# A change to a kernel

A Trainium2 kernel in raw Bass. Each change is traced through the code before it is run; then its result is given, and at the end why.

## The inputs

From the reference program:

~~~python
kernel_name = 'mk_early_fusion_embed_d1_tok_img768_r4_804004'
~~~

The reference program's inputs, by name, type and shape:

~~~text
x: float32 [64, 3, 64, 64]
x_txt: int32 [64, 77]
mask_BS_i1_0: int32 [64, 77]
pos_BS: int32 [64, 77]
mask_BS_i0_1: int32 [64, 77]
itok_BS_0_3: int32 [64, 77]
itok_BS_0_9: int32 [64, 77]
L0_tok_W: float32 [192, 768]
L0_tok_b: float32 [192]
L0_txt_W_word: float32 [30522, 192]
L0_txt_W_type: float32 [2, 192]
L0_txt_W_pos: float32 [128, 192]
L0_txt_W_match_ent: float32 [2, 192]
L0_txt_W_sf_ent: float32 [4, 192]
L0_txt_W_match_tok: float32 [2, 192]
L0_txt_W_sf_tok: float32 [4, 192]
L0_txt_W_etype: float32 [10, 192]
L0_txt_W_atype_ent: float32 [2, 192]
L0_txt_W_amatch: float32 [4, 192]
L0_txt_ln_gamma: float32 [192]
L0_txt_ln_beta: float32 [192]
L0_attn_w_qkv: float32 [192, 768]
L0_attn_temp: float32 [12, 1]
L0_attn_w_out: float32 [768, 192]
L0_attn_b_out: float32 [192]
L0_ffn_P: float32 [8, 192, 16]
L0_ffn_C: float32 [8, 64, 16]
L0_ffn_W1: float32 [8, 64, 16, 32]
L0_ffn_b1: float32 [8, 64, 32]
L0_ffn_W2: float32 [8, 64, 32, 16]
L0_ffn_b2: float32 [8, 64, 16]
L0_ffn_G1: float32 [128, 64]
L0_ffn_g1b: float32 [64]
L0_ffn_G2: float32 [64, 192]
L0_ffn_g2b: float32 [192]
~~~

## The kernel

This version passes the check below. Parts that the changes do not touch are left out, as marked.

~~~python
from contextlib import ExitStack
import numpy as np
import concourse.bass as bass
from concourse import mybir
from concourse.alu_op_type import AluOpType as ALU
ACT = mybir.ActivationFunctionType
AX = mybir.AxisListType
F32 = mybir.dt.float32
BF16 = mybir.dt.bfloat16
I32 = mybir.dt.int32
B = 64
NI, NT = 16, 77
N = NI + NT
TOK = B * N
D = 192
# ... lines 16 to 18 left out
JJ = 11
# ... lines 20 to 24 left out
CH = INNER // 128
UB = 4
UT = UB * N
ST = 124
SUB = UT // ST
UNITS = B // UB
S, R, M, H, G = 8, 16, 64, 32, 64
E = S * M
# ... lines 33 to 35 left out
EB, KH = M // 16, H // 8
PAIRS = S // 2
BLOCKS = 2 * EB
# ... lines 39 to 70 left out
def wait(eng, sem, value):
    if isinstance(value, int) and value <= 0:
        return
    eng.wait_ge(sem, value)
def dve_gated(tile, duo, piece=1):
    before = sum(d < duo for d in DVE_DUOS)
# ... lines 77 to 79 left out
    before = sum(1 if d in POOL_DUOS else 2 for d in range(duo))
# ... lines 81 to 100 left out
def build(nc, t):
    with ExitStack() as ctx:
        def sem(name):
            return ctx.enter_context(nc.semaphore(name))
        def sb(name, shape, dt=F32):
            return ctx.enter_context(nc.sbuf_tensor(name, shape, dt))
        h0 = nc.dram_tensor("h0_scratch", (TOK, D), F32, kind="Internal").ap()
        h1d = nc.dram_tensor("h1_scratch", (TOK, D), F32, kind="Internal").ap()
        zq = nc.dram_tensor("z_parts", (3, S * R, TOK), BF16, kind="Internal").ap()
        bq = nc.dram_tensor("bias_codes", (S * R, TOK), F32, kind="Internal").ap()
        gq = nc.dram_tensor("gates", (E, TOK), F32, kind="Internal").ap()
        rq = nc.dram_tensor("gate_scales", (S, TOK), F32, kind="Internal").ap()
        ident = sb("ident", [128, 128])
        w1s = sb("w1_stack", [ZROWS, E * H], BF16)
        w2p = sb("w2_pad", [128, S * 16, 32])
# ... lines 116 to 120 left out
        class Carver:
            def __init__(self, start=0, end=ARENA):
                self.at, self.end = start, end
            def __call__(self, rows, shape, dt=F32):
                words = int(np.prod(shape)) * (2 if dt == BF16 else 4)
                words = -(-words // 4)
                ap = arena[0:rows, self.at:self.at + words]
# ... lines 128 to 146 left out
        w2f = cr(128, [EB, S, KH * R])
# ... lines 148 to 150 left out
        wpos = c1(128, [D])
        wsmall = c1(128, [D])
        rowidx = c1(SMALL, [1])
        iota_i = c1(128, [1], I32)
        iota_f = c1(128, [1])
        widx = c1(TT, [JJ * 4], I32)
        pos_ids = c1(128, [B * NT], I32)
        small_ids = c1(SMALL, [B * NT], I32)
        word_even = c1(TT, [2, 4, D])
        ohp = c1(128, [2, 4, TT])
        ohs = c1(128, [2, 4, TT])
        emb = c1(TT, [2, 4 * D])
        tst = c1(TT, [4, 6])
        tmv = c1(TT, [4, 2])
        tve = c1(TT, [4])
        trs = c1(TT, [4])
        tneg = c1(TT, [4])
        mhalf = c1(TT, [4])
        tgam = c1(TT, [D])
        tbet = c1(TT, [D])
        tout = c1(TT, [2, 4, D])
        img = c1(128, [2, D])
        b1f = c1(32, [EB, 128])
        b2f = c1(128, [PAIRS, R])
        cl = Carver(LATE)
        w1h = cl(128, [3, 2048], BF16)
        b1h = cl(32, [3, 512], BF16)
        wq = cl(DH2, [2, INNER])
        wout = cl(128, [CH, D])
        cl_weights_end = cl.at
        bout = cl(ST, [D])
        tempc = cl(128, [1])
        maskh = cl(128, [CH, HEADS])
        headsel = cl(128, [CH, 128])
        pz = cl(DH2, [2, 128])
        cbd = cl(128, [E])
        cw = Carver(cl.at)
        word_odd = cw(TT, [2, 4, D])
        c2 = Carver(0, LATE)
        wv = c2(128, [CH, UT])
        wsq = c2(128, [CH, UT])
        wpi = c2(128, [CH, UT])
        attended_end = c2.at
        st, mv, ve, nm, nb, rs, xn, xT = {}, {}, {}, {}, {}, {}, {}, {}
        def norm_tiles(k):
            st[k] = c2(ST, [SUB, 6])
            mv[k] = c2(ST, [SUB, 2])
            ve[k] = c2(ST, [SUB])
            nm[k] = c2(ST, [SUB])
            nb[k] = c2(ST, [SUB])
# ... lines 201 to 207 stand in the diff
        w2pi = c2(128, [CH, UT])
        n2 = c2(128, [CH, UB])
        n2m = c2(128, [CH, UB])
        inv = c2(128, [CH, UB])
        lsel = c2(128, [UB, CH, 32])
        lg = c2(128, [N])
        nmax = c2(128, [1])
        pe_ = c2(128, [N])
        psm = c2(128, [1])
        prc = c2(128, [1])
        pix = c2(128, [N + 1])
        pss = c2(128, [1])
        pse = c2(128, [1])
        rsc = c2(128, [CH, UB])
        dots = c2(128, [CH, UB])
        dsc = c2(128, [CH, UB])
        dmi = c2(128, [CH, UB])
        natt = c2(128, [CH, UB])
        attention_end = c2.at
        mh2 = c2(ST, [SUB])
        norm_tiles("G")
        h1 = c2(ST, [SUB, D])
        zf = c2(128, [UT])
        zr = c2(128, [UT])
        zh = c2(128, [3, UT], BF16)
        sc = c2(ST, [SUB, S, M + 8])
        v8 = c2(ST, [SUB, S, 8])
        v4 = c2(ST, [SUB, S, 8])
        mr = c2(ST, [SUB, S, M + 8])
        sd = c2(ST, [SUB, E])
        se = c2(ST, [SUB, E])
        gu = c2(ST, [SUB, E])
        vd = c2(ST, [SUB, S, 4])
        vx = c2(ST, [SUB, S, 4])
# ... lines 242 to 247 stand in the diff
        c3 = Carver()
        gst = c3(128, [2, PAIRS, TN])
        zst = c3(ZROWS, [2, PAIRS, TN], BF16)
        assert c3.at <= attended_end
        hid = c3(128, [2, 2, TN])
        code = c3(128, [TN])
        y1 = c3(G + 1, [TN])
        biased = c3(128, [TN])
        space0 = c3(128, [PAIRS, TN])
        assert c3.at <= attention_end
        bias_t = c3(128, [TN])
        scale_t = c3(128, [TN])
        h1t = c3(ST, [TSUB, D])
        outt = c3(ST, [2, TSUB, D])
        late_spaces = [c3(128, [PAIRS, TN]) for _ in range(SPACES - EARLY_SPACES)]
        assert c3.at <= LATE
        cg = Carver(ct.at, cl_weights_end)
        space1, space2 = cg(128, [PAIRS, TN]), cg(128, [PAIRS, TN])
        ce = Carver(cl.at)
        space3 = ce(128, [PAIRS, TN])
        spaces = [space0, space1, space2, space3] + late_spaces
        assert len(spaces) == SPACES
        s_w = sem("weights_loaded")
        s_w1f, s_w2f, s_b2f = sem("w1_raw_loaded"), sem("w2_raw_loaded"), sem("b2_raw_loaded")
        s_const = sem("pool_constants")
        s_cstd = sem("dve_constants")
        s_zero = sem("constants_zeroed")
        s_wc, s_ws = sem("w1_cast_to_part"), sem("w1_rest_taken")
        s_bc = sem("b2_placed")
        s_w2c = sem("w2_placed")
        s_stack = sem("w1_stack_written")
        s_xt = sem("patches_loaded")
        s_tf, s_tl, s_gb = sem("first_text_loaded"), sem("text_ids_loaded"), sem("gamma_beta_loaded")
        s_pad = sem("padding_zeroed")
        s_ix = sem("word_ids_loaded")
        s_tneg, s_xm = sem("means_negated"), sem("mean_taken_off")
        s_word = [sem(f"words_gathered{q}") for q in range(4)]
        s_oh, s_tps, s_emb, s_tst = sem("onehots_made"), sem("table_rows_summed"), sem("emb_summed"), sem("text_stats")
        s_tmv, s_tve, s_trs, s_tn = sem("text_moments"), sem("text_var_eps"), sem("text_rstd"), sem("text_normed")
        s_tmul, s_to = sem("text_scaled"), sem("text_ready")
        s_todma = [sem("text_stored0"), sem("text_stored1")]
        s_ips, s_iev = sem("image_summed"), sem("image_copied")
        s_idma = [sem("image_stored0"), sem("image_stored1")]
# ... lines 291 to 297 stand in the diff
        s_nb = {k: sem(f"mean_term_{k}") for k in "AG"}
        s_rs = {k: sem(f"rstd_{k}") for k in "AG"}
        s_nmean = {k: sem(f"mean_negated_{k}") for k in "AG"}
        s_xn = {k: sem(f"normed_{k}") for k in "AG"}
        s_tp = {k: sem(f"transposed_{k}") for k in "AG"}
        s_xt_ = {k: sem(f"xT_copied_{k}") for k in "AG"}
        s_wp = sem("w_product")
        s_wv, s_wsq = sem("w_copied"), sem("w_squared")
        s_nm, s_inv, s_L = sem("norms_floored"), sem("norms_inverted"), sem("head_weights")
        s_lg, s_lt, s_lm, s_pe = sem("logits"), sem("logits_tempered"), sem("logits_max"), sem("logits_exp")
        s_pr, s_pi, s_ps, s_pse, s_pix = (sem("pi_recip"), sem("pi_made"), sem("pi_sum"), sem("pi_sum_eps"),
                                          sem("pi_complete"))
        s_pb = sem("pi_spread")
        s_wpi, s_rsc = sem("w_pi"), sem("pi_scale_copied")
        s_w2pi = sem("w2_pi")
        s_dt, s_ds, s_dm, s_na = sem("dots_summed"), sem("dots_scaled"), sem("dots_negated"), sem("neg_attn")
        s_o, s_hp, s_h1, s_h1d = sem("attended"), sem("out_product"), sem("h1_ready"), sem("h1_stored")
        s_z, s_zf, s_z1, s_zr, s_z2, s_z3, s_zd = (sem("z_product"), sem("z_copied"), sem("z_part1"), sem("z_rest"),
                                                   sem("z_part2"), sem("z_part3"), sem("z_stored"))
        s_sp, s_sc, s_v8, s_v4, s_mr = (sem("scores"), sem("scores_copied"), sem("top8"), sem("top4"),
                                        sem("chosen_marked"))
        s_sd, s_se, s_gu, s_gs, s_gr = (sem("scores_shifted"), sem("scores_exp"), sem("gates_raw"),
                                        sem("top4_summed"), sem("gate_scales_made"))
        s_vd, s_vx = sem("top4_shifted"), sem("top4_exp")
        s_rp, s_rt, s_rd = sem("gate_scales_transposed"), sem("gate_scales_copied"), sem("gate_scales_stored")
        s_gt, s_gc, s_gd = sem("gates_transposed"), sem("gates_copied"), sem("gates_stored")
        s_gl = [sem(f"gates_loaded{q}") for q in range(2)]
        s_zl = [sem(f"codes_loaded{q}") for q in range(2)]
        s_ones = sem("one_rows_set")
        s_hp1, s_hid = sem("hidden_product"), sem("hidden_gelu")
        s_gat, s_pg = sem("hidden_gated"), sem("hidden_gated_by_pool")
        s_code = sem("chunk_decoded")
        s_f1, s_y1, s_f2, s_out = sem("g1_product"), sem("g1_gelu"), sem("g2_product"), sem("out_added")
        s_h1l, s_od = sem("h1_loaded"), [sem("out_stored0"), sem("out_stored1")]
        def wait_apart(eng, *waits):
            held = [(sm, v if isinstance(v, int) else eng.to_reg(v)) for sm, v in waits]
            if any(not isinstance(v, int) for _, v in held):
                eng.wait_ge(s_const, 1)
            for sm, v in held:
                wait(eng, sm, v)
        def duo_banks(duo):
            low = bank_of((duo, 0))
            assert duo not in WRAPS
            return ring[:, low:low + 2, 0:TN]
        def duo_bank(duo, k):
            return ring[:, bank_of((duo, k)), 0:TN]
        def gt_bank(s):
            return banks[s]
        def chunk(s, hb, k):
            return (s * KH + k) * EB + hb
        h0_b = h0.rearrange("(b n) d -> b n d", b=B)
        h0_u = h0.rearrange("(u s p) d -> u p s d", s=SUB, p=ST)
# ... lines 350 to 356 left out
        def units_first(ap, e):
            return ap.rearrange("p (e k m h) -> p e k h m", e=EB, k=KH, m=16)[:, e]
        def stacked(ap, e):
            return ap.rearrange("p (k h e m) -> p e k h m", e=EB, k=KH, m=16)[:, e]
        def word(jj):
            return (word_even, word_odd)[jj % 2][:, jj // 2 % 2]
        def normed(rows=TT):
            return ring[0:rows, 4:6, 0:2 * D]
# ... lines 365 to 376 left out
            eng.wait_ge(s_w2c, 1)
        def has(u):
            return not isinstance(u, int) or 0 <= u < UNITS
        def stage2_over(eng):
            eng.wait_ge(s_stack, 16 * 9)
            wait(eng, s_h1d, 16 * UNITS)
            wait(eng, s_zd, 48 * UNITS)
            wait(eng, s_gd, 16 * UNITS)
            wait(eng, s_bd, 16 * UNITS)
            wait(eng, s_rd, 16 * UNITS)
        block = ctx.enter_context(nc.Block())
        @block.sync
        def _(sp):
            sp.dma_start(widx, t["word_ids"]).then_inc(s_ix, 16)
            sp.dma_start(rowidx, t["row_index"]).then_inc(s_tf, 16)
            early, late = slice(0, EARLY), slice(EARLY, B * NT)
            sp.dma_start(small_ids[:, early], t["small_ids"][:, early]).then_inc(s_tf, 16)
            sp.dma_start(pos_ids[:, early], t["pos_ids"][0:1, early].to_broadcast([128, EARLY])).then_inc(s_tf, 16)
            sp.dma_start(wpos, t["w_pos"]).then_inc(s_tf, 16)
            sp.wait_ge(s_pad, 1)
            sp.dma_start(wsmall[0:SMALL], t["w_small"]).then_inc(s_tf, 16)
            sp.dma_start(tgam, t["gamma"][0:1, :].to_broadcast([TT, D])).then_inc(s_gb, 16)
            sp.dma_start(tbet, t["beta"][0:1, :].to_broadcast([TT, D])).then_inc(s_gb, 16)
            sp.dma_start(small_ids[:, late], t["small_ids"][:, late]).then_inc(s_tl, 16)
            sp.dma_start(pos_ids[:, late],
                         t["pos_ids"][0:1, late].to_broadcast([128, B * NT - EARLY])).then_inc(s_tl, 16)
            sp.dma_start(wtok, t["tok_w"].rearrange("(c p) e -> p c e", p=128)).then_inc(s_xt, 16)
            sp.dma_start(tokb[0:1], t["tok_b"]).then_inc(s_xt, 16)
            sp.dma_start(xt, t["x"].rearrange("(c p) n -> p c n", p=128)).then_inc(s_xt, 16)
            for s in range(S):
                sp.dma_start(b1f[KH * s:KH * s + KH],
                             t["b1"][16 * s:16 * s + 16].rearrange("(e k) x -> k e x", e=EB)).then_inc(s_w1f, 16)
            sp.dma_start(b2f, t["b2"]).then_inc(s_b2f, 16)
            sp.dma_start(g1w[:], t["g1"]).then_inc(s_w, 16)
            sp.dma_start(g1b[:], t["g1b"]).then_inc(s_w, 16)
            sp.dma_start(g2w[0:G], t["g2"]).then_inc(s_w, 16)
            sp.dma_start(g2w[G:G + 1], t["g2b"]).then_inc(s_w, 16)
            for h in range(2):
                sp.dma_start(wq[:, h], t["w_qkv"][DH2 * h:DH2 * h + DH2]).then_inc(s_w2l, 16)
            sp.dma_start(wout, t["w_out"].rearrange("(c p) e -> p c e", p=128)).then_inc(s_w2l, 16)
            sp.dma_start(bout, t["b_out"][0:1, :].to_broadcast([ST, D])).then_inc(s_w2l, 16)
            for h in range(2):
                sp.dma_start(pz[:, h], t["pz"][DH2 * h:DH2 * h + DH2]).then_inc(s_w2l, 16)
            sp.wait_ge(s_zero, 1)
            for b in range(UB):
                sp.dma_start(tempc[32 * b:32 * b + HEADS], t["temp"]).then_inc(s_w2l, 16)
            for s in range(S):
                sp.dma_start(cbd[R * s:R * s + R, M * s:M * s + M], t["ct"][R * s:R * s + R]).then_inc(s_w2l, 16)
            def store_text(jj, par):
                wait_apart(sp, (s_to, jj + 1))
# ... lines 427 to 448 stand in the diff
            def store_h1(u):
                wait_apart(sp, (s_h1, 2 * (u + 1)))
                sp.dma_start(h1_u[u], h1).then_inc(s_h1d, 16)
            def store_codes(u):
                wait_apart(sp, (s_z3, u + 1))
                for p in range(3):
                    sp.dma_start(zq[p, :, bass.ds(u * UT, UT)], zh[:, p]).then_inc(s_zd, 16)
            def store_gates(u):
                wait_apart(sp, (s_gc, SUB * (u + 1)))
                sp.dma_start(gq_w[:, :, bass.ds(u * UT, UT)], gh).then_inc(s_gd, 16)
            def store_bias(u):
                wait_apart(sp, (s_bt, u + 1))
                sp.dma_start(bq[:, bass.ds(u * UT, UT)], bt).then_inc(s_bd, 16)
            def store_scales(u):
                wait_apart(sp, (s_rt, u + 1))
# ... lines 464 to 471 stand in the diff
                if has(u3):
# ... lines 473 to 478 stand in the diff
                    load_xr(n1)
            pass_sp(-2)
            stage1_over(sp)
            for i in range(-1, UNITS + 1):
                pass_sp(i)
            def load_codes(tile, half):
                for i in range(6):
                    sp.dma_start(zst[R * i:R * i + R, half],
                                 zq_r[ZP[i], half, :, :, bass.ds(tile * TN, TN)]).then_inc(s_zl[half], 16)
            def load_gates(tile, o):
                for h in range(2):
                    sp.dma_start(gst[64 * h:64 * h + 64, o],
                                 gq_r[o, :, :, bass.ds(tile * TN, TN)]).then_inc(s_gl[o], 16)
            sp.wait_ge(s_h1, 2 * UNITS)
            sp.wait_ge(s_zd, 48 * (UNITS - 2))
            sp.wait_ge(s_gd, 16 * (UNITS - 3))
            load_codes(0, 0)
            load_gates(0, 0)
            pass_sp(UNITS + 1)
            load_codes(0, 1)
            load_gates(0, 1)
            pass_sp(UNITS + 2)
            pass_sp(UNITS + 3)
            pass_sp(UNITS + 4)
            stage2_over(sp)
            def load_bias(tile):
                wait_apart(sp, (s_cb, tile))
                sp.dma_start(bias_t, bq[:, bass.ds(tile * TN, TN)]).then_inc(s_bl, 16)
                sp.dma_start(scale_t, rq[:, bass.ds(tile * TN, TN)].unsqueeze(1).to_broadcast([S, R, TN])).then_inc(s_bl, 16)
            def load_h1(tile):
                wait_apart(sp, (s_out, TSUB // 2 * tile))
                sp.dma_start(h1t, h1_t[tile]).then_inc(s_h1l, 16)
            def store_out(tile, par):
                wait_apart(sp, (s_out, TSUB // 2 * (tile + 1)))
                sp.dma_start(out_t[tile], outt[:, par]).then_inc(s_od[par], 16)
            load_h1(0)
            load_bias(0)
            for par in range(2):
                sp.sem_inc(s_od[par], 16)
            def refill(tile, o):
                wait_apart(sp, (s_hp1, 2 * DUOS * (tile - 1) + DUOS * (o + 1)))
                load_codes(tile, o)
                last = DUOS // 2 * (o + 1) - 1
                wait_apart(sp, (s_gat, dve_gated(tile - 1, last)), (s_pg, pool_gated(tile - 1, last)))
                load_gates(tile, o)
            refill(1, 0)
            refill(1, 1)
            for i in range(0, (TILES - 2) // 2):
                for k in range(2):
                    tile = 2 * i + 1 + k
# ... lines 529 to 540 left out
        def _(pool):
# ... lines 542 to 578 left out
            for jj in range(2, JJ):
                text_rstd(jj)
                if jj + 4 < JJ:
# ... lines 582 to 586 left out
            def rstd(k, u, eps):
                wait_apart(pool, (s_mv[k], u + 1), (s_xn[k], u))
# ... lines 589 to 603 left out
            def shift(u, s):
                pool.wait_ge(s_v8, SUB * u + s + 1)
                wait(pool, s_se, SUB * (u - 1) + s + 1)
                p_.tensor_tensor(sd[:, s].rearrange("p (a b) -> p a b", a=S), sc[:, s, :, 0:M],
                                 v8[:, s, :, 0:1].to_broadcast([ST, S, M]), ALU.subtract).then_inc(s_sd, 1)
# ... lines 609 to 617 left out
            def residual_biased(u):
                pool.wait_ge(s_xr, 16 * (u + 1))
                wait(pool, s_h1, 2 * u)
                p_.tensor_tensor(xb, xr, bout.unsqueeze(1).to_broadcast([ST, SUB, D]), ALU.add).then_inc(s_xb, 1)
            def pass_pool(i):
                n2, u0, u1, u2 = i + 2, i, i - 1, i - 2
# ... lines 624 to 633 left out
                if has(n2):
                    rstd("A", n2, EPS_LN)
                if has(u0):
                    residual_biased(u0)
# ... lines 638 to 642 left out
                if has(n2):
                    mean_term("A", n2)
# ... lines 645 to 655 left out
            pool.wait_ge(s_w2l, 16 * (6 + UB + S))
# ... lines 657 to 660 left out
            pool.wait_ge(s_sd, SUB * UNITS)
            p_.memset(y1[G:G + 1], 1.0).then_inc(s_ones, 1)
            def gate_duo(tile, duo):
                quad, block, k, j = parts(duo)
                if duo == first_pool[block // EB]:
                    pool.wait_ge(s_gl[block // EB], 32 * (tile + 1))
                if tile == 0 and duo == min(d for d in POOL_DUOS if d >= FIRST_LATE):
                    stage2_over(pool)
                if first_of_quad(duo, POOL_DUOS):
                    wait(pool, s_code, QUADS * tile + quad - SPACES + 1)
                pool.wait_ge(s_hid, banks_gelu(tile, duo))
                p_.tensor_tensor(spaces[quad % SPACES][:, j:j + 2], hid[:, POOL_DUOS.index(duo) % 2],
                                 gst[:, block // EB, j:j + 2], ALU.mult).then_inc(s_pg, 1)
            def scale_code(tile):
                pool.wait_ge(s_ba, tile + 1)
                p_.tensor_tensor(code, biased, scale_t, ALU.mult).then_inc(s_cb, 1)
            first_pool = [min(d for d in POOL_DUOS if d >= DUOS // 2 * o) for o in range(2)]
            def pool_tile(tile, first):
                for duo in POOL_DUOS:
                    gate_duo(tile, duo)
                    if duo == BIAS_AFTER and not first:
                        scale_code(tile - 1)
            pool_tile(0, True)
            for tile in range(1, TILES):
                pool_tile(tile, False)
            scale_code(TILES - 1)
        @block.scalar
        def _(act):
            a_ = nc.scalar
            def image(k):
                act.wait_ge(s_ips, k + 1)
                wait(act, s_idma[k % 2], 16 * (k // 2))
                a_.copy(img[:, k % 2], banks[2 + k % 2][:, 0:D]).then_inc(s_iev, 1)
                act.wait_ge(s_iev, k + 1)
                act.dma_start(h0_b[8 * k:8 * k + 8, 0:NI, :], img[:, k % 2]).then_inc(s_idma[k % 2], 16)
            def mean_off(jj):
                act.wait_ge(s_tneg, jj + 1)
                wait(act, s_to, jj)
                for bb in range(4):
                    out = normed()[:, bb // 2, D * (bb % 2):D * (bb % 2) + D]
                    last = a_.activation(out, emb[:, jj % 2, D * bb:D * bb + D], ACT.Identity,
                                         bias=tneg[:, bb:bb + 1])
                last.then_inc(s_xm, 1)
            def b2_placed():
                for o in range(2):
                    rows = slice(64 * o, 64 * o + 64)
                    last = a_.copy(b2p[rows, :, 16 * o:16 * o + 16], b2f[rows])
                last.then_inc(s_bc, 1)
            def stack_part(i):
                act.dma_start(w1s[R * i:R * i + R].rearrange("r (s x) -> r s x", s=S),
# ... lines 711 to 718 stand in the diff
                if jj < 4:
                    image(2 * jj)
                    image(2 * jj + 1)
                if jj == 3:
                    act.wait_ge(s_ips, 8)
                    act.dma_start(w1f, t["w1"]).then_inc(s_w1f, 16)
                if jj == 7:
                    act.wait_ge(s_w1f, 16 * (S + 1))
                    for e in range(EB):
                        a_.copy(stacked(w1h[:, 0], e), units_first(w1f, e))
                    a_.copy(b1h[:, 0].rearrange("p (h x) -> p h x", h=8),
                            b1f.rearrange("p e (m h) -> p h (e m)", h=8)).then_inc(s_wc, 1)
                    act.wait_ge(s_b2f, 16)
                    act.wait_ge(s_zero, 1)
                    b2_placed()
                if jj == 10:
                    act.wait_ge(s_w2f, 16 * 2 * EB * EB)
                    w2v = w2f.rearrange("p g (j o) (k r) -> p g o j k r", o=2, r=R)
                    w2o = w2p[:].rearrange("p (j o k g) c -> p g o j k c", j=PAIRS, o=2, k=KH)
                    for g in range(EB):
                        for o in range(2):
                            last = a_.copy(w2o[:, g, o, :, :, 16 * o:16 * o + 16], w2v[:, g, o])
                    last.then_inc(s_w2c, 1)
                if jj == 9:
                    act.wait_ge(s_ws, 1)
                    a_.copy(w1h[:, 1], w1r)
                    a_.copy(b1h[:, 1], b1r).then_inc(s_wc, 1)
            stage1_over(act)
            def norm(k, u, src):
                act.wait_ge(s_rs[k], u + 1)
                act.wait_ge(s_nb[k], u + 1)
                wait(act, s_tp[k], u)
                for s in range(SUB):
                    last = a_.activation(xn[k][:, s], src[:, s], ACT.Identity, bias=nb[k][:, s:s + 1],
                                         scale=rs[k][:, s:s + 1])
                last.then_inc(s_xn[k], 1)
            def copy_xT(k, u):
                act.wait_ge(s_tp[k], u + 1)
                a_.copy(xT[k], ring[0:DH2, 4:6, 0:UT]).then_inc(s_xt_[k], 1)
            def w_copy(u, c):
                act.wait_ge(s_wp, CH * u + c + 1)
                wait(act, s_w2pi, CH * (u - 1) + c + 1)
                src = ring[:, c % 4, 0:UT]
                a_.copy(wv[:, c], src).then_inc(s_wv, 1)
                for b in range(UB):
                    last = a_.activation(wsq[:, c, N * b:N * b + N], src[:, N * b:N * b + N], ACT.Square,
                                         accum_out=n2[:, c, b:b + 1])
                last.then_inc(s_wsq, 1)
                if (u, c) in STACK_PARTS:
                    stack_part(STACK_PARTS[u, c])
# ... lines 769 to 775 left out
            def copy_scales(u):
                act.wait_ge(s_rp, u + 1)
                wait(act, s_rd, 16 * u)
                a_.copy(rt, banks[2][0:SUB * S, UT:UT + ST]).then_inc(s_rt, 1)
# ... lines 780 to 796 left out
            def logits_exp(u):
                act.wait_ge(s_lm, u + 1)
                a_.activation(pe_, lg, ACT.Exp, bias=nmax, accum_out=psm).then_inc(s_pe, 1)
            def scores_exp(u, s):
                act.wait_ge(s_sd, SUB * u + s + 1)
                wait(act, s_gu, SUB * (u - 1) + s + 1)
                a_.activation(se[:, s], sd[:, s], ACT.Exp).then_inc(s_se, 1)
            def top4_exp(u):
                act.wait_ge(s_vd, u + 1)
                wait(act, s_gs, u)
                a_.activation(vx, vd, ACT.Exp).then_inc(s_vx, 1)
                if u == UNITS - 1:
                    a_.activation(psm[0:1], psm[0:1], ACT.Gelu_apprx_tanh)
            def gates_copy(u, s):
                act.wait_ge(s_gt, SUB * u + s + 1)
                if s == 0:
                    if u == 0:
                        act.wait_ge(s_stack, 16 * 9)
                    wait(act, s_gd, 16 * u)
                    wait(act, s_bp, u)
                a_.copy(gh[:, :, ST * s:ST * s + ST],
                        gt_bank(s)[:, 0:4 * ST].rearrange("p (a b) -> p a b", a=4)).then_inc(s_gc, 1)
            def pass_act(i):
                n1, u0, u1, u2, u3, u4 = i + 1, i, i - 1, i - 2, i - 3, i - 4
                if has(u1):
                    w_copy(u1, 3)
                    w_copy(u1, 4)
                    w_copy(u1, 5)
                if has(u3):
                    z_copy(u3)
                    z_part1(u3)
                if has(u4):
                    top4_exp(u4)
                if has(u3):
                    scores_copy(u3, 0)
                    scores_copy(u3, 1)
                    z_part2(u3)
                    scores_exp(u3, 0)
                    scores_copy(u3, 2)
                if has(u1):
                    logits_exp(u1)
                if has(u4):
                    gates_copy(u4, 2)
                if has(u3):
                    scores_exp(u3, 1)
                    gates_copy(u3, 0)
                    gates_copy(u3, 1)
                if has(u4):
                    copy_bias(u4)
                if has(u2):
                    norm("G", u2, h1)
# ... lines 848 to 854 stand in the diff
                    copy_scales(u4)
                if has(u0):
                    w_copy(u0, 1)
                if has(u2):
                    copy_xT("G", u2)
                if has(u3):
                    scores_exp(u3, 2)
                if has(u0):
                    w_copy(u0, 2)
            for i in range(-1, UNITS + 4):
                pass_act(i)
            act.wait_ge(s_ones, 2)
            act.wait_ge(s_w, 64)
            def gelu(tile, duo):
                if duo in DVE_DUOS:
                    for k in range(2):
                        act.wait_ge(s_hp1, 2 * (DUOS * tile + duo) + k + 1)
                        product = duo_bank(duo, k)
                        a_.activation(product, product, ACT.Gelu_apprx_tanh).then_inc(s_hid, 1)
                    return
                act.wait_ge(s_hp1, 2 * (DUOS * tile + duo + 1))
                to_pool = hid[:, POOL_DUOS.index(duo) % 2]
                wait(act, s_pg, pool_gated(tile, duo) - 2)
                if duo in WRAPS:
                    for k in range(2):
                        product = duo_bank(duo, k)
                        last = a_.activation(to_pool[:, k], product, ACT.Gelu_apprx_tanh)
                    last.then_inc(s_hid, 1)
                else:
                    product = duo_banks(duo)
                    a_.activation(to_pool, product, ACT.Gelu_apprx_tanh).then_inc(s_hid, 1)
            def gelu_out(tile):
                act.wait_ge(s_f1, tile + 1)
                a_.activation(y1[0:G], ring[0:G, bank_of(("f1", 0)), 0:TN], ACT.Gelu_apprx_tanh,
                              bias=g1b[:]).then_inc(s_y1, 1)
            def tile_act(tile, first):
                for duo in range(DUOS):
                    gelu(tile, duo)
                    if not first:
                        if duo == OUT1_AT:
                            gelu_out(tile - 1)
            tile_act(0, True)
            for tile in range(1, TILES):
                tile_act(tile, False)
            gelu_out(TILES - 1)
        @block.vector
        def _(dve):
            v_ = nc.vector
            v_.memset(tokb, 0.0)
            v_.memset(wsmall, 0.0).then_inc(s_pad, 1)
            v_.memset(ohs, 0.0)
# ... lines 906 to 915 left out
            type_set(slice(0, EARLY))
# ... lines 917 to 942 left out
            def text_step(jj, par):
                old = not isinstance(jj, int) or jj > 0
                if not isinstance(jj, int) or 0 < jj < JJ - 1:
# ... lines 946 to 954 left out
                for bb in range(4):
                    last = v_.bn_stats(tst[:, bb], emb[:, par, D * bb:D * bb + D])
# ... lines 957 to 972 left out
            type_set(slice(EARLY, B * NT))
# ... lines 974 to 983 left out
            for e in range(EB):
# ... lines 985 to 999 left out
            dve.wait_ge(s_w2l, 16 * (6 + UB + S))
            def bn_stats(k, u, src):
                for s in range(SUB):
                    last = v_.bn_stats(st[k][:, s], src[:, s])
                last.then_inc(s_st[k], 1)
            def bn_aggr(k, u):
# ... lines 1006 to 1008 left out
                last.then_inc(s_mv[k], 1)
            def top8(u, s):
                n = SUB * u + s
                wait_apart(dve, (s_sc, n + 1), (s_sd, n - SUB + 1))
                for g in range(S):
# ... lines 1014 to 1018 left out
            def mark(u, s):
                wait_apart(dve, (s_v4, SUB * u + s + 1))
                for g in range(S):
                    last = v_.match_replace(mr[:, s, g], v4[:, s, g], sc[:, s, g], CHOSEN)
                last.then_inc(s_mr, 1)
            def raw(u, s):
# ... lines 1025 to 1028 left out
                v_.scalar_tensor_tensor(out=gu[:, s].rearrange("p (a b) -> p a b", a=S), in0=mr[:, s, :, 0:M],
                                        scalar=CHOSEN, in1=se[:, s].rearrange("p (a b) -> p a b", a=S),
                                        op0=ALU.is_equal, op1=ALU.mult).then_inc(s_gu, 1)
            def top4_shifted(u):
                dve.wait_ge(s_v8, SUB * (u + 1))
                wait(dve, s_vx, u)
                v_.tensor_tensor(vd, v8[:, :, :, 0:4], v8[:, :, :, 0:1].to_broadcast([ST, SUB, S, 4]),
# ... lines 1036 to 1059 left out
                v_.reciprocal(pix[:, N:N + 1], pse).then_inc(s_pix, 1)
            def w_pi(u, c):
                dve.wait_ge(s_pb, CH * u + (5 if c < 5 else 6))
                x = (N + 1) * (c % 5)
                pb = ring[:, 0:UB, x:x + N + 1]
                v_.tensor_tensor(wpi[:, c].rearrange("p (b n) -> p b n", b=UB),
                                 wv[:, c].rearrange("p (b n) -> p b n", b=UB), pb[:, :, 0:N],
                                 ALU.mult).then_inc(s_wpi, 1)
                v_.tensor_copy(rsc[:, c], pb[:, :, N]).then_inc(s_rsc, 1)
            def attn_dots(u, c):
                dve.wait_ge(s_w2pi, CH * u + c + 1)
                v_.tensor_reduce(dots[:, c], w2pi[:, c].rearrange("p (b n) -> p b n", b=UB), AX.X,
                                 ALU.add).then_inc(s_dt, 1)
            def dots_scaled(u):
                dve.wait_ge(s_dt, CH * (u + 1))
                dve.wait_ge(s_rsc, CH * (u + 1))
                v_.tensor_tensor(dsc, dots, rsc, ALU.mult).then_inc(s_ds, 1)
            def dots_negated(u):
                dve.wait_ge(s_ds, u + 1)
                v_.tensor_scalar(dmi, dsc, -1.0, -1.0, ALU.mult, ALU.add).then_inc(s_dm, 1)
            def neg_attn(u):
                dve.wait_ge(s_dm, u + 1)
                v_.reciprocal(natt, dmi).then_inc(s_na, 1)
            def norms_floored(u):
                dve.wait_ge(s_wsq, CH * (u + 1))
                v_.tensor_scalar(n2m, n2, 1e-24, None, ALU.max).then_inc(s_nm, 1)
            def norms_inverted(u):
                dve.wait_ge(s_nm, u + 1)
                v_.reciprocal(inv, n2m).then_inc(s_inv, 1)
            def head_weights(u):
                dve.wait_ge(s_inv, u + 1)
                v_.tensor_tensor(lsel[:, :, :, 0:HEADS], maskh.unsqueeze(1).to_broadcast([128, UB, CH, HEADS]),
                                 inv.rearrange("p c b -> p b c").unsqueeze(3).to_broadcast([128, UB, CH, HEADS]),
                                 ALU.mult).then_inc(s_L, 1)
            def logits_tempered(u):
                dve.wait_ge(s_lg, u + 1)
                v_.tensor_scalar(lg, banks[2][:, 0:N], tempc, None, ALU.mult).then_inc(s_lt, 1)
            def logits_max(u):
                dve.wait_ge(s_lt, u + 1)
                v_.tensor_reduce(nmax, lg, AX.X, ALU.max, negate=True).then_inc(s_lm, 1)
            def residual(u, half):
                dve.wait_ge(s_hp, 2 * u + half + 1)
                if half == 0:
                    dve.wait_ge(s_xb, u + 1)
                    wait(dve, s_h1d, 16 * u)
                    wait(dve, s_xn["G"], u)
                    v_.tensor_tensor(h1[:, 0:2], banks[3][0:ST, 0:2 * D].rearrange("p (a b) -> p a b", a=2),
                                     xb[:, 0:2], ALU.add).then_inc(s_h1, 1)
                else:
                    v_.tensor_tensor(h1[:, 2], banks[2][0:ST, 0:D], xb[:, 2], ALU.add).then_inc(s_h1, 1)
# ... lines 1110 to 1117 stand in the diff
            def pass_dve(i):
                n2, u0, u1, u2, u3 = i + 2, i, i - 1, i - 2, i - 3
                if has(u1):
                    dots_scaled(u1)
                if has(n2):
                    bn_stats_x0(n2)
                if has(u1):
                    dots_negated(u1)
                if has(u3):
                    top4(u3, 2)
                if has(u1):
                    neg_attn(u1)
                if has(u3):
                    mark(u3, 2)
                if has(u0):
                    norms_floored(u0)
                    norms_inverted(u0)
                if has(u3):
                    top4_shifted(u3)
                if has(u0):
                    head_weights(u0)
                if has(u3):
                    raw(u3, 2)
                    top4_summed(u3)
                if has(n2):
                    bn_aggr("A", n2)
                if has(u3):
                    scales_made(u3)
                if has(u2):
                    top8(u2, 0)
                if has(u0):
                    logits_tempered(u0)
                if has(u2):
                    top8(u2, 1)
                    top4(u2, 0)
                if has(u0):
                    logits_max(u0)
                if has(u2):
                    mark(u2, 0)
                if has(u0):
                    pi_recip(u0)
                if has(u2):
                    top4(u2, 1)
                if has(u0):
                    pi_made(u0)
                if has(u2):
                    raw(u2, 0)
                if has(u0):
                    pi_sum(u0)
                if has(u2):
# ... lines 1168 to 1199 left out
            def gate_duo(tile, duo):
                quad, block, k, j = parts(duo)
                if duo == first_dve[block // EB]:
                    dve.wait_ge(s_gl[block // EB], 32 * (tile + 1))
# ... lines 1204 to 1207 left out
                for p in range(2):
                    dve.wait_ge(s_hid, banks_gelu(tile, duo, p))
                    v_.tensor_tensor(spaces[quad % SPACES][:, j + p], duo_bank(duo, p),
                                     gst[:, block // EB, j + p], ALU.mult).then_inc(s_gat, 1)
# ... lines 1212 to 1246 left out
        def _(pe):
            t_ = nc.tensor
            def image(k):
# ... lines 1250 to 1253 left out
                t_.matmul(banks[2 + k % 2][:, 0:D], ones_row, tokb, start=False, stop=True).then_inc(s_ips, 1)
# ... lines 1255 to 1278 left out
            pe.wait_ge(s_w2l, 16 * (6 + UB + S))
            def transposes(k, u):
                pe.wait_ge(s_xn[k], u + 1)
                if k == "A":
                    wait(pe, s_gc, SUB * (u - 3) + 2)
                else:
                    pe.wait_ge(s_xt_["A"], min(u + 3, UNITS))
# ... lines 1286 to 1291 left out
            def w_product(u, c):
                if c == 0:
                    pe.wait_ge(s_xt_["A"], u + 1)
# ... lines 1295 to 1299 left out
                for h in range(2):
                    mm = t_.matmul(o, wq[:, h, 128 * c:128 * c + 128], xT["A"][:, h], start=(h == 0), stop=(h == 1))
# ... lines 1302 to 1308 left out
            def scales_transposed(u):
                pe.wait_ge(s_gr, u + 1)
                t_.transpose(banks[2][0:SUB * S, UT:UT + ST], gr.rearrange("p a b -> p (a b)"),
# ... lines 1312 to 1318 left out
            def scores(u, s):
# ... lines 1320 to 1323 left out
                for j in range(PAIRS):
                    rows = slice(32 * j, 32 * j + 32)
                    last = t_.matmul(ring[0:ST, j, 128 * s:128 * s + 128], zf[rows, ST * s:ST * s + ST],
                                     cbd[rows, 128 * j:128 * j + 128], start=True, stop=True)
# ... lines 1328 to 1339 left out
            def spread_pi(u, c):
# ... lines 1341 to 1347 left out
                for b in range(UB):
                    rows = slice(32 * b, 32 * b + 32)
                    last = t_.matmul(ring[:, b, x:x + N + 1], headsel[rows, c], pix[rows], start=True, stop=True)
# ... lines 1351 to 1375 left out
            def pass_pe(i):
# ... lines 1377 to 1393 left out
                if has(u0):
                    transposes("A", u0)
# ... lines 1396 to 1440 left out
            def hidden(tile, duo):
                quad, block, k, j = parts(duo)
                o, eb = divmod(block, EB)
# ... lines 1444 to 1453 left out
            def decode(tile, quad):
# ... lines 1455 to 1459 left out
                o, eb = divmod(block, EB)
# ... lines 1461 to 1503 left out
def kernel(**inputs):
# ... lines 1505 to 1514 left out
    rows = [a[n].shape[0] for n, _ in tables]
    arrays = {
# ... lines 1517 to 1521 left out
        "small_ids": np.concatenate([np.repeat(ids(i).reshape(1, -1), r, 0) for (_, i), r in zip(tables, rows)]),
        "row_index": np.concatenate([np.arange(r) for r in rows]).astype(np.float32).reshape(-1, 1),
# ... lines 1524 to 1536 left out
        "w2": a["L0_ffn_W2"].reshape(8, 4, 16, 4, 8, 16).transpose(2, 4, 0, 1, 3, 5).reshape(128, 2048),
# ... lines 1538 to 1553 left out
~~~

## The check

Each version is built for the chip and then run in the instruction-level simulator with its race detector on. The run must end, and the outputs must be finite and agree with the reference within bounds. A version can fail by a data race, a semaphore race, a deadlock, NaN or inf, wrong values, a read of memory that it has not written, or a refusal by the build. The simulator fills memory that was never written with NaN and refuses most reads of bytes that still belong to an earlier tile. The race detector takes semaphore waits and drains, with what follows from them, as order. Queue order serves between TensorE's matmuls and transposes, except in the row-tile case below; on another engine it does not order a compute instruction's write after an earlier compute instruction's read, whatever the distance. It also counts as data races, when nothing orders them, two engines on one PSUM bank and 32-partition quadrant, reads included; two matmuls from different row tiles of one tiling mode into one bank and quadrant; and two Pool instructions in which different Q7 cores both read or both write the same 16 partitions, the cores being counted from each operand's start partition. A wait on an engine's compute instruction covers its earlier compute instructions. Most reads of SBUF or PSUM bytes last written under another tensor's name are refused, padding included.

## Change 1, to the kernel above

~~~diff
--- before.py
+++ after.py
@@ -201,7 +201,6 @@
             rs[k] = c2(ST, [SUB])
             xn[k] = c2(ST, [SUB, D])
             xT[k] = c2(DH2, [2, UT])
-        x0 = c2(ST, [SUB, D])
         xr = c2(ST, [SUB, D])
         xb = c2(ST, [SUB, D])
         norm_tiles("A")
@@ -242,6 +241,7 @@
         gs = c2(ST, [SUB, S])
         gr = c2(ST, [SUB, S])
         rt = c2(SUB * S, [ST])
+        x0 = c2(ST, [2, SUB, D])
         ct = Carver(LATE, LATE + 3 * 1024 + 3 * 256)
         gh = ct(128, [4, UT])
         bt = ct(128, [UT])
@@ -291,7 +291,8 @@
         s_w2l = sem("attention_weights_loaded")
         s_c2 = sem("attention_constants")
         s_c2d = sem("attention_constants_dve")
-        s_x0, s_xr, s_xb = sem("x0_loaded"), sem("residual_loaded"), sem("residual_biased")
+        s_x0 = [sem(f"x0_loaded_{k}") for k in range(2)]
+        s_xr, s_xb = sem("residual_loaded"), sem("residual_biased")
         s_st = {k: sem(f"stats_{k}") for k in "AG"}
         s_mv = {k: sem(f"moments_{k}") for k in "AG"}
         s_ve = {k: sem(f"var_eps_{k}") for k in "AG"}
@@ -427,22 +428,12 @@
                 for bb in range(4):
                     dst = h0_b[16 * bb:16 * bb + 16, bass.ds(NI + 7 * jj, 7), :]
                     sp.dma_start(dst, tout[:, par, bb]).then_inc(s_todma[par], 16)
-            for jj in range(6):
+            for jj in range(JJ):
                 store_text(jj, jj % 2)
-            sp.wait_ge(s_ips, 8)
-            w2_from = t["w2"].rearrange("(m g a) (s e x) -> a e g m s x", m=16, a=2, s=S, e=EB)
-            for e in range(EB):
-                for a in range(2):
-                    for g in range(EB // 2):
-                        rows = slice(64 * a + 16 * e, 64 * a + 16 * e + 16)
-                        sp.dma_start(w2f[rows, 2 * g], w2_from[a, e, 2 * g]).then_inc(s_w2f, 16)
-                        sp.dma_start(w2f[rows, 2 * g + 1], w2_from[a, e, 2 * g + 1]).then_inc(s_w2f, 16)
-                store_text(6 + e, e % 2)
-            store_text(10, 0)
             stage1_stored(sp)
             def load_x0(u):
-                wait_apart(sp, (s_xn["A"], u))
-                sp.dma_start(x0, h0_u[u]).then_inc(s_x0, 16)
+                wait_apart(sp, (s_xn["A"], u - 1))
+                sp.dma_start(x0[:, u % 2], h0_u[u]).then_inc(s_x0[u % 2], 16)
             def load_xr(u):
                 wait_apart(sp, (s_xb, u))
                 sp.dma_start(xr, h0_u[u]).then_inc(s_xr, 16)
@@ -464,8 +455,6 @@
                 sp.dma_start(rq_u[u], rt).then_inc(s_rd, 16)
             def pass_sp(i):
                 n2, n1, u1, u2, u3, u4 = i + 2, i + 1, i - 1, i - 2, i - 3, i - 4
-                if has(n2):
-                    load_x0(n2)
                 if has(u4):
                     store_bias(u4)
                     store_scales(u4)
@@ -473,6 +462,8 @@
                     store_gates(u3)
                 if has(u2):
                     store_codes(u2)
+                if has(n2):
+                    load_x0(n2)
                 if has(u1):
                     store_h1(u1)
                 if has(n1):
@@ -711,8 +702,16 @@
                               w1h[:, WP[i]]).then_inc(s_stack, 16)
             def stack_bias(p):
                 act.dma_start(w1s[6 * R + p:6 * R + p + 1], b1h[:, p]).then_inc(s_stack, 16)
+            w2_from = t["w2"].rearrange("(m g a) (s e x) -> a e g m s x", m=16, a=2, s=S, e=EB)
+            def load_w2(e):
+                for a in range(2):
+                    for g in range(EB):
+                        rows = slice(64 * a + 16 * e, 64 * a + 16 * e + 16)
+                        act.dma_start(w2f[rows, g], w2_from[a, e, g]).then_inc(s_w2f, 16)
             for jj in range(JJ):
                 mean_off(jj)
+                if jj in (4, 5, 6, 8):
+                    load_w2((4, 5, 6, 8).index(jj))
                 if jj >= 8:
                     act.wait_ge(s_wc, 1)
                     stack_part((0, 3, 5)[jj - 8])
@@ -848,7 +847,7 @@
                 if has(u0):
                     copy_xT("A", u0)
                 if has(n1):
-                    norm("A", n1, x0)
+                    norm("A", n1, x0[:, n1 % 2])
                 if has(u0):
                     w_copy(u0, 0)
                 if has(u4):
@@ -1110,8 +1109,9 @@
                     if u == UNITS - 1:
                         v_.memset(zst[96:ZROWS], 1.0).then_inc(s_ones, 1)
             def bn_stats_x0(u):
-                dve.wait_ge(s_x0, 16 * (u + 1))
-                bn_stats("A", u, x0)
+                dve.wait_ge(s_x0[u % 2], 16 * (u // 2 + 1))
+                wait(dve, s_mv["A"], u)
+                bn_stats("A", u, x0[:, u % 2])
             def bn_stats_h1(u):
                 dve.wait_ge(s_h1, 2 * (u + 1))
                 bn_stats("G", u, h1)
~~~

### Trace

**Step 1. The hunks.**
- Layout: single `x0` leaves the slot before `xr`. A pair `x0 [2, SUB, D]` goes after `rt`, so everything from `xr` to `rt` moves down by 2304 bytes.
- Semaphores: `s_x0` becomes a list of two.
- SP, stage 1: the w2 loads go away with their `s_ips` wait, and the text stores become one loop over `JJ`.
- `load_x0`: waits for `s_xn["A"] >= u - 1`, writes half `u % 2` and increments `s_x0[u % 2]`.
- `pass_sp`: `load_x0(n2)` moves from first place to after `store_codes(u2)`.
- ACT: gains `load_w2(e)` at jj 4, 5, 6 and 8. `norm("A", n1, ...)` reads `x0[:, n1 % 2]`.
- DVE: `bn_stats_x0` waits on the half's semaphore and on `s_mv["A"] >= u`.

**Step 2. Space and overlays.** `wv`, `wsq` and `wpi` are 3 × 8928 = 26784 bytes, which is `attended_end`. With `xr` and `xb` (4608), norm tiles (5424), `w2pi` (8928), norms (288), `lsel` (3072), logits and pi (1140) and five 96-byte tiles (480), `attention_end` is 50724. Does `c3` still fit below it? `TSUB` is not printed. With 4 × 124 = 496 columns, `space0` ends at 45632, which fits. The pair adds 2304 bytes net at the tail; `LATE` and the carver's check are left out, so that bound cannot be formed. The first half of `x0` is loaded after `stage1_stored(sp)` and before `stage1_over(sp)`, and its new slot may lie over late stage-1 tiles whose base is not printed. This stays open, with no visible fault.

**Step 3. The w2 loads.** Four calls × 2 × 4 = 32 DMAs give 512, which equals `16 * 2 * EB * EB` with EB = 4. The removed `sp.wait_ge(s_ips, 8)` has a counterpart: ACT runs `act.wait_ge(s_ips, 8)` at jj == 3, before the first load at jj == 4. The last load is issued at jj == 8, and ACT waits `s_w2f` at jj == 10. The operands keep their shape: 16 partitions by S by 64. The text stores keep their parities: the old `6 + e, e % 2` equals `jj % 2`, and 10 uses half 0. This hunk is sound.

**Step 4. The half buffers.** Unit 2 reuses half 0 after `s_xn["A"] >= 1`, when ACT has finished `norm("A", 0)`. Unit 15 waits for 14, so unit 13 is done. The counts match: unit 0 needs 16 on half 0, unit 5 needs 48 on half 1 (units 1, 3, 5), unit 15 needs 128. The load of u + 2 comes after the use of u, so one semaphore never has two such DMAs in flight.

**Step 5. Statistics.** `st["A"]` used to be protected by the single buffer. Now `wait(dve, s_mv["A"], u)` puts the previous aggregation before the overwrite. Is `mv["A"]` protected too? For i >= 0, `norms_floored(i)` waits `s_wsq >= CH * (i + 1)`, reached by `w_copy(i, 5)` in ACT pass i + 1, after `norm("A", i + 1)`. Pass -1 lacks this wait, so `bn_aggr("A", 1)` depends on its own wait, which is among the lines left out. Not decided.

**Step 6. The moved `load_x0`.** The new order on SP in pass i is `store_bias(i-4)`, `store_scales(i-4)`, `store_gates(i-3)`, `store_codes(i-2)`, `load_x0(i+2)`. Can those waits be met before x0(i+2) exists? Passes -2 to 1 contain none of these stores before the load, so none of them can hold the loads of units 0 to 3. Pass 2 first runs `store_codes(0)`, which waits `s_z3 >= 1`, then loads x0(4). ACT does `z_copy(u3)` for unit 0 in its pass 3. Whether that needs DVE work behind `bn_stats_x0(4)` passes through PE lines left out, so pass 3 is the clearer case.

**Step 7. SP pass 3.** `has(u3)` holds with u3 = 0. `store_gates(0)` runs `wait_apart(sp, (s_gc, SUB * (u + 1)))`, that is `s_gc >= 3`. Only after it comes `load_x0(5)`.

Who brings `s_gc` to 3? In ACT pass 3, `gates_copy(u3, 0)` and `gates_copy(u3, 1)` give 2. The third is `gates_copy(u4, 2)` with u4 = 0, in ACT pass 4.

Earlier in ACT pass 4 stands `top4_exp(u4)`, which has `act.wait_ge(s_vd, u + 1)`, so `s_vd >= 1`.

**Step 8. Who brings `s_vd` to 1.** It is `top4_shifted(u3)` on DVE with u3 = 0, hence DVE pass 3. In `pass_dve` the order is `dots_scaled(u1)`, then `bn_stats_x0(n2)`, then later `top4(u3, 2)`, `mark(u3, 2)` and `top4_shifted(u3)`. At i = 3, n2 = 5, so DVE first stops at `dve.wait_ge(s_x0[1], 16 * (5 // 2 + 1))`, that is 48. Units 1 and 3 supply 32; the last 16 come from `load_x0(5)` alone.

**Step 9. Closing the loop.** SP waits `s_gc >= 3` before it issues x0(5). ACT cannot reach the third gate copy until `s_vd >= 1`. DVE cannot reach `top4_shifted(0)` until x0(5) has landed. Is there another producer? The `s_x0[1]` increments come only from `load_x0`, and each printed queue runs in its own program order. `raw(u3, 2)` for slot 2 also stands behind the same DVE wait.

Did the former order avoid this? There `load_x0(5)` opened pass 3 and needed only `s_xn["A"] >= 5`, from `norm("A", 4)` in ACT pass 3, which stands before ACT pass 4. The move creates the cycle, and the extra half does not help, because the load is never issued.

**Step 10. Weighing.** The possible race on `mv["A"]` and the overlay of the first `x0` half rest on unseen lines. The cycle SP, ACT, DVE, SP rests on printed lines and occurs on every schedule, at pass 3 at the latest. The forecast is a deadlock: SP held at `s_gc`, ACT at `s_vd` or before it, DVE at `s_x0`.

Verdict before the run: it deadlocks (chance of passing: 4 in 100).

### Result

The version deadlocked.

~~~text
DeadlockException: Deadlock detected!
simulate(): machine quiescent with 11 timeline(s) still parked — deadlock:
  Core 0: DVE waits for SP, SP waits for PL, PL waits for DVE.
  Core 0: DVE is stuck at I-7928 (EventSemaphore, just before kernel.py:1002): x0_loaded_0 (Sem143) is 32 and must be >= 48. SP I-182 (DMACopy, kernel.py:436) would add 16, but comes 3 instructions after I-178, where SP is stuck; 5 more instructions would add to it.
  Core 0: SP is stuck at I-178 (DMACopy, kernel.py:446): z_part3 (Sem197) is 0 and must be >= 1. PL I-1088 (TensorTensor, kernel.py:594) would add 1, but comes 11 instructions after I-1073, where PL is stuck; 15 more instructions would add to it.
  Core 0: PL is stuck at I-1073 (EventSemaphore, just before kernel.py:608): neg_attn (Sem187) is 1 and must be >= 2. DVE I-7935 (Reciprocal, kernel.py:1081) would add 1, but comes 5 instructions after I-7928, where DVE is stuck; 14 more instructions would add to it.
  Core 0: PE is stuck at I-13421 (EventSemaphore, just before kernel.py:1336): head_weights (Sem170) is 2 and must be >= 3. DVE I-7941 (TensorTensor, kernel.py:1090) would add 1, but comes 8 instructions after I-792
~~~

## Trying a fix

The message closes the ring in pass 2, the case that step 6 left open. DVE, in `bn_stats_x0(4)`, needs `s_x0[0]` at 48; units 0 and 2 gave 32. SP is held in `store_codes(0)` at `s_z3 >= 1`, ahead of `load_x0(4)`. Pool, ahead of its z part, needs `s_na >= 2`, and `neg_attn(1)` stands behind that DVE wait. The moved `load_x0(n2)` set this off; step 9's ring through `s_gc` has the same root. The load must precede every store of its pass, which cures both. Step 5 noted a possible gap too: in pass -1, `bn_aggr("A", 1)` could overwrite `mv["A"]` while Pool reads unit 0, unless its own wait, which is among the lines left out, prevents it, since the load no longer waits for `norm("A", 0)`. A wait on `s_xn["A"]` just before the aggregation supplies that order and leaves the early load and statistics alone.

~~~diff
--- before.py
+++ after.py
@@ -456,4 +456,6 @@
             def pass_sp(i):
                 n2, n1, u1, u2, u3, u4 = i + 2, i + 1, i - 1, i - 2, i - 3, i - 4
+                if has(n2):
+                    load_x0(n2)
                 if has(u4):
                     store_bias(u4)
@@ -463,6 +465,4 @@
                 if has(u2):
                     store_codes(u2)
-                if has(n2):
-                    load_x0(n2)
                 if has(u1):
                     store_h1(u1)
@@ -1141,4 +1141,5 @@
                     top4_summed(u3)
                 if has(n2):
+                    wait(dve, s_xn["A"], n2)
                     bn_aggr("A", n2)
                 if has(u3):
~~~

`load_x0(n2)` again needs only `s_xn["A"] >= n2 - 1` in its pass, so no store of that pass can hold it. The added DVE wait asks for 1 in pass -1, from `norm("A", 0)`, which needs only unit 0's moments; from pass 0 on `norms_floored` already implies it. No new ring is visible. What remains is the overlay of the first half of `x0` on late stage-1 tiles and the earlier w2 loads, both resting on left-out lines. A pass is likely. Chance of passing: 82 in 100.

The patched version passed the check.

The run confirms that `load_x0(n2)` ahead of the stores ends the deadlock; it was not run on a chip. "must precede every store of its pass" is too wide: the message and trace show it for codes and gates only. The `mv["A"]` gap was a guess at left-out lines. Its wait, not tested alone, may be more order than needed: in pass -1 it gives up overlap of `bn_aggr("A", 1)` with `norm("A", 0)`.

## Why change 1 failed

The rule comes from the code and the message: a queue stopped on a semaphore never issues the load behind it. Before the change `load_x0(n2)` opened each SP pass, so no store of the same pass stood between DVE and its data. PE, short of `head_weights`, is another victim of the DVE stop. A chip would be harmed too (not run): the Trainium skill's page on debugging hangs names an unsatisfiable set of semaphore waits as a usual cause.

The trace in hindsight. Steps 7 to 9 decided it, and the blamed move is the real cause, but the ring that they close is a later one.
- Step 7 takes up pass 3, which step 6 had called the clearer case, but SP never reaches `store_gates(0)`. It stops one pass earlier, at `store_codes(0)`, the place step 6 had raised and left.
- Step 10, "SP held at `s_gc`": SP is held at `s_z3`, and the third member of the reported ring is Pool, at `s_na`, not ACT. DVE's missing load is unit 4 on half 0, not unit 5 on half 1.

The Pool link is in left-out lines; step 6 looked to PE lines for it. The patched version's pass settles, under this check, the doubt of step 2 (overlay, space), since the layout stands there unchanged. It does not settle step 5 (`mv["A"]`), because the patch put a wait before that aggregation.

To carry over. When a load is moved behind stores on one in-order queue, check for each store wait whether its producer, through any chain of engines, needs the data of that same load; a second buffer does not help a load that is never issued.
